# A change to a kernel

A Trainium2 kernel in raw Bass. Each change is traced through the code before it is run; then its result is given, and at the end why.

## The inputs

From the reference program:

~~~python
kernel_name = 'mk_cond_seq_d2_seqx_r4_04b5e0'
~~~

The reference program's inputs, by name, type and shape:

~~~text
x: float32 [2, 1024, 256]
cond_1024: float32 [2, 256]
mask_BxS_bk1: bool [2, 1024]
L0_cond_qkv_w: float32 [768, 256]
L0_cond_qkv_b: float32 [768]
L0_cond_proj_w: float32 [256, 256]
L0_cond_proj_b: float32 [256]
L0_cond_fc1_w: float32 [1024, 256]
L0_cond_fc1_b: float32 [1024]
L0_cond_fc2_w: float32 [256, 1024]
L0_cond_fc2_b: float32 [256]
L0_cond_ada_w: float32 [1536, 256]
L0_cond_ada_b: float32 [1536]
L1_cond_ln_g: float32 [256]
L1_cond_ln_b: float32 [256]
L1_cond_Wg: float32 [256, 256]
L1_cond_bg: float32 [256]
L1_cond_Wb: float32 [256, 256]
L1_cond_bb: float32 [256]
L1_cond_Wqkv: float32 [768, 256]
L1_cond_bqkv: float32 [768]
L1_cond_Wp: float32 [256, 256]
L1_cond_bp: float32 [256]
L1_cond_W1: float32 [1024, 256]
L1_cond_b1: float32 [1024]
L1_cond_W2: float32 [256, 1024]
L1_cond_b2: float32 [256]
~~~

## The kernel

This version passes the check below. Parts that the changes do not touch are left out, as marked.

~~~python
import math
from contextlib import ExitStack
import concourse.bass as bass
from concourse import mybir
ALU = mybir.AluOpType
ACT = mybir.ActivationFunctionType
AX = mybir.AxisListType
F32 = mybir.dt.float32
BF16 = mybir.dt.bfloat16
U8 = mybir.dt.uint8
P = 128
B, N, C = 2, 1024, 256
H, HD = 16, 16
MLP = 4 * C
TT = N // P
CC = C // P
HG = 4
GROUPS = H // HG
QW = 512
QH = N // QW
TQ = QW // P
KT = N // P
ITEMS = GROUPS * QH
STEPS = ITEMS * KT
FC = MLP // P
TB = 4
BW = N // TB
LAYERS = 2
UNITS = LAYERS * B
EPS = (1e-6, 1e-5)
GELU_SCALE = (2.0 / math.pi) ** 0.5
GELU_CUBE = 0.044715
MASKED = -float(2 ** 30)
PARTS_Q = (0, 0, 0, 1, 1, 2)
PARTS_K = (0, 1, 2, 0, 1, 0)
ROW_MASK = len(PARTS_Q) * HD
ROW_MAX = ROW_MASK + 1
ROWS = ROW_MAX + 3
NA, NM, NJ = 2, 3, 2
LEAD = 12
VW = HD + 1
CW = 32
SLOTS = 3
COLS = dict(qk0=0, qk1=4, fc1=8, mod=16, lng=28, lnb=30)
NCOLS = 32
ROWV = ("v0", "v1", "proj0", "proj1", "fc2", "gate_msa", "gate_mlp", "gamma", "beta", "ln_g", "ln_b")
def schedule():
    plan = []
    def norm(u, k):
        return [[("stats", u, k, 0)], [("stats", u, k, 1)],
                *[[("xn", u, k, th)] + [("lnT", u, k, th, cc) for cc in range(CC)] for th in range(2)]]
    def before(u):
        return [*norm(u, 0), *[[("qk", u, j), ("qk", u, j + 4)] for j in range(4)], [("bias_in", u, 0)]]
    def after(u):
        def half(th):
            return [[("opT", u, th, cc) for cc in range(CC)], [("proj", u, t) for t in range(4 * th, 4 * th + 4)]]
        if u >= B:
            return [x for th in range(2) for x in (*half(th), [("stats", u, 1, th)] + [("fin", u, t) for t in range(4 * th, 4 * th + 4)])]
        n = norm(u, 1)
        steps = [*half(0), n[0], *half(1), *n[1:]]
        steps[-1].append(("bias_in", u, 1))
        for tb in range(TB):
            f = [("fc1", u, tb, k) for k in range(4)]
            g = [("tanh", u, tb, k) for k in range(4)]
            o = [("gelu", u, tb, k) for k in range(4)]
            steps += [[f[0]], [g[0], f[1]], [o[0], g[1]], [f[2], o[1]], [g[2], f[3]], [o[2], g[3]], [o[3]],
                      [("fc2", u, tb, 0), ("fc2", u, tb, 1)]]
        return steps
    def maxima(step, k):
        u, i, m = step // STEPS, step // KT % ITEMS, 4 * (step % KT) + k
        if u >= UNITS:
            return []
        return [("smax", u, i, m)] + ([("neg", u, i)] if m == 4 * KT - 1 else [])
    def max_rows(step):
        u, i = step // STEPS, step // KT % ITEMS
        return [("mrow", u, i)] if step % KT == KT - 1 and 0 <= u < UNITS else []
    first = before(0)
    plan += first[0] + first[1] + [("mod", 0)] + first[2]
    plan += [("qk", 0, 0), ("qk", 0, 4), *first[3], ("qk", 0, 1), ("qk", 0, 5), ("load", 0, 0), ("load", 0, 1)]
    plan += [("qk", 0, j) for j in (2, 6)] + [("v", 0, t) for t in range(4)] + [("qk", 0, j) for j in (3, 7)]
    plan += [("v", 0, t) for t in range(4, TT)] + [("load", 0, 2)]
    side = [[("mod", 1)], *[[("rows", b, k)] for b in range(B) for k in range(2)]] + [[x] for y in before(1)[:-1] for x in y]
    for step in range(LEAD):
        for k in range(4):
            plan += maxima(step, k)
# ... lines 86 to 88 left out
    for steps in side:
        plan += steps
    for u in range(UNITS):
        last = u == UNITS - 1
        side = [[], []] + (after(u - 1) if u > 0 else [])
        if 0 < u < UNITS - 1:
            stats0, stats1, xn0, xn1, qk0, *qks = before(u + 1)
            side[-4] += stats0
            side[-2] += xn0
            side += [stats1 + qk0, xn1, *qks]
        if u == 0:
            side += [[("rows", b, k)] for b in range(B) for k in (2, 3)] + [[("bias_in", b, 0)] for b in range(B)]
        if last:
            end = after(u)
            side += [[]] * (7 * KT + 2 - len(side)) + end[:3]
        for i in range(ITEMS):
            for s in range(KT):
                step = u * STEPS + i * KT + s + LEAD
# ... lines 107 to 125 left out
                    plan.append(("load", u, 2))
                if (i, s) == (2, 1):
                    plan.append(("load", u, 3))
                if (i, s) == (5, 5) and not last:
                    plan.append(("load", u + 1, 0))
                if (i, s) == (6, 1) and not last:
                    plan.append(("load", u + 1, 1))
        assert not side, len(side)
    plan += [("pv", u, ITEMS - 1, KT - 1), ("evac", u, ITEMS - 1), ("oT", u, ITEMS - 1)]
    for steps in end[3:]:
        plan += steps
    return plan
def taker(e):
    kind = e[0]
    if kind in ("mod", "rows", "v", "oT", "proj", "fc2"):
        return "dve"
    if kind == "qk":
        return "dve" if e[1] // B == 0 and e[2] < 4 else "act"
    if kind in ("lnT", "mrow", "opT", "fc1"):
        return "act"
    return None
def splitter(e):
    return "dve" if e[1:] in ((0, 4), (0, 5)) else "pool"
def build(nc, x, cT, mask, adaT, WgT, WbT, qkvT0, qkvT1, projT0, projT1, fc1T, fc2T, cols, rows, out):
    plan = schedule()
# ... lines 151 to 157 left out
    counts = {}
    seen = {}
    for e in plan:
        seen[e[0]] = seen.get(e[0], 0) + 1
        counts[e] = seen[e[0]]
    scratch = nc.dram_tensor("qk_parts", (2, 2, 3, C, N), BF16, kind="Internal").ap()
    mask_rows = nc.dram_tensor("mask_rows", (3, 2, N), BF16, kind="Internal").ap()
    with ExitStack() as ctx:
        def sb(name, shape, dt=F32):
            return ctx.enter_context(nc.sbuf_tensor(name, shape, dt))
        def bank(name):
            return ctx.enter_context(nc.psum_tensor(name, [P, 512], F32))
        def sem(name):
            return ctx.enter_context(nc.semaphore(name))
        xs = sb("xs", [P, B * TT, C])
        xn = sb("xn", [P, 4, C])
        stat = sb("stat", [P, TT, 6])
        mv = sb("mv", [P, TT, 2])
        rstd = sb("rstd", [P, 2, TT])
# ... lines 177 to 180 left out
        qs = [sb(f"qs{i}", [P, HG, N], BF16) for i in range(SLOTS)]
        ks = [sb(f"ks{i}", [P, HG, N], BF16) for i in range(SLOTS)]
        va = sb("va", [P, KT, H, VW])
        prob = sb("prob", [P, 2, HG, QW])
# ... lines 185 to 193 left out
        ge = sb("ge", [P, FC, BW])
# ... lines 195 to 201 left out
        gate = sb("gate", [P, B, 4, C])
# ... lines 203 to 205 left out
        cs = sb("cs", [P, CC, B])
        sig = sb("sig", [P, 2, CC, B])
        sc = sb("sc", [P, CC, B])
# ... lines 209 to 215 left out
        scB = gef[:, 1024:1536].rearrange("p (k b n) -> p k b n", k=CC, b=B)
        cB = gef[:, 1536:2048].rearrange("p (k b n) -> p k b n", k=CC, b=B)
# ... lines 218 to 220 left out
        A = [bank(f"A{i}") for i in range(NA)]
        acc = bank("acc")
        M = [bank(f"M{i}") for i in range(NM)]
        J = [bank(f"J{i}") for i in range(NJ)]
# ... lines 225 to 232 left out
        s_ones = [sem(f"s_ones{i}") for i in range(SLOTS)]
        s_act0 = sem("s_act0")
        s_dve0 = sem("s_dve0")
# ... lines 236 to 246 left out
        pool_self = sem("pool_self")
        stats_done = sem("stats_done")
        rstd_done = sem("rstd_done")
        xn_done = sem("xn_done")
        biased = sem("biased")
        parts_done = [sem(f"parts_done{i}") for i in range(2)]
        stored = [sem(f"stored{i}") for i in range(2)]
        loaded = [sem(f"loaded{i}") for i in range(SLOTS)]
        st_full = sem("st_full")
        exp_done = sem("exp_done")
# ... lines 257 to 259 left out
        mx_out = sem("mx_out")
# ... lines 261 to 264 left out
        tanh_done = sem("tanh_done")
        gelu_done = sem("gelu_done")
        fin_x = sem("fin_x")
        fin_out = sem("fin_out")
        s_out = [sem(f"s_out{k}") for k in range(4)]
        block = ctx.enter_context(nc.Block())
        def slot(u, g):
            return (u * GROUPS + g) % SLOTS
        def loads(u, g):
            return (u * GROUPS + g) // SLOTS + 1
        def item(u, i):
            return u * ITEMS + i
        def wait_bank(eng, e):
            n = jobs[e][0]
            if n >= NJ:
                _, w, c = jobs[order[n - NJ]]
                eng.wait_ge(job_out[w], c)
            return J[n % NJ]
        def job_ready(eng, e):
            eng.wait_ge(job_full, jobs[e][0] + 1)
            return J[jobs[e][0] % NJ]
        def job_taken(eng, e):
            _, w, c = jobs[e]
            eng.wait_ge(job_out[w], c)
        LOADS = 2 * len(PARTS_Q) + 2
        @block.sync
        def _(sp):
            def load_x(b, th):
                sp.dma_start(xs[:, b * TT + 4 * th:b * TT + 4 * th + 4, :],
                             x[b, th * 512:(th + 1) * 512].rearrange("(t p) c -> p t c", p=P)).then_inc(s_x[b][th], 16)
# ... lines 295 to 307 left out
            def store_parts(u, j):
                n = counts[("qk", u, j)]
                sp.wait_ge(parts_done[(n - 1) % 2], (n + 1) // 2)
                if u >= 2 and j == 0:
                    for g in range(GROUPS):
                        sp.wait_ge(loaded[slot(u - 2, g)], 16 * LOADS * loads(u - 2, g))
                side, cc, th = j // 4, j // 2 % 2, j % 2
                dst = scratch[u % 2, side, :, cc * P:(cc + 1) * P, th * 512:(th + 1) * 512]
                sp.dma_start(dst.rearrange("r c n -> c r n"), parts[:, (n - 1) % 2, :, :]).then_inc(stored[(n - 1) % 2], 16)
            def load_group(u, g):
                s = slot(u, g)
# ... lines 319 to 324 left out
                if n < SLOTS:
                    sp.wait_ge(s_ones[n], 1)
                if n >= SLOTS:
                    pu, pg = divmod(n - SLOTS, GROUPS)
                    sp.wait_ge(st_full, counts[("st", pu, 2 * pg + 1, 7, 3)])
                    sp.wait_ge(mx_full, counts[("smax", pu, 2 * pg + 1, 31)])
                rows_h = slice(g * HG * HD, (g + 1) * HG * HD)
                for dst, side, which in ((qs[s], 0, PARTS_Q), (ks[s], 1, PARTS_K)):
                    for r, part in enumerate(which):
                        sp.dma_start(dst[r * HD:(r + 1) * HD, :, :],
                                     scratch[u % 2, side, part, rows_h, :].rearrange("(h d) n -> d h n", d=HD)).then_inc(loaded[s], 16)
                kind = u if u < B else 2
                for side, dst in enumerate((qs[s], ks[s])):
                    sp.dma_start(dst[ROW_MASK:ROW_MASK + 1, :, :],
                                 mask_rows[kind:kind + 1, side:side + 1, :].to_broadcast([1, HG, N])).then_inc(loaded[s], 16)
            def put_max(u, i):
                e = ("mrow", u, i)
                job_taken(sp, e)
                s, qh = slot(u, i // 2), i % 2
                k = item(u, i) % 2
                for part in range(3):
                    sp.dma_start(qs[s][ROW_MAX + part:ROW_MAX + part + 1, :, qh * QW:(qh + 1) * QW],
                                 mrow[part * HG:(part + 1) * HG, k, :]).then_inc(mrow_in[k], 16)
# ... lines 348 to 363 left out
        def _(pe):
            def mod(part):
                if part == 0:
                    pe.wait_ge(s_dve0, 1)
                pe.wait_ge(s_ada[part], (16, 48)[part])
                bank_ = wait_bank(pe, ("mod", part))
                chunks = ([(wada, sc, m) for m in (0, 1, 2, 3)],
                          [(wada, sc, m) for m in (6, 7, 8, 9)] + [(wg, cs, 0), (wg, cs, 1), (wb, cs, 0), (wb, cs, 1)])[part]
                for n, (w, v, m) in enumerate(chunks):
                    for k in range(CC):
                        mm = pe.matmul(bank_[:, n * B:(n + 1) * B], w[:, k, m * P:(m + 1) * P], v[:, k, :],
                                       start=(k == 0), stop=(k == CC - 1))
                mm.then_inc(job_full, 1)
            def rows_(b, n):
                bank_ = wait_bank(pe, ("rows", b, n))
                w, v = ((wada[:, :, 2 * C:3 * C], scB), (wada[:, :, 5 * C:6 * C], scB), (wg, cB), (wb, cB))[n]
                for k in range(CC):
                    mm = pe.matmul(bank_[:, 0:C], v[:, k, b, :], w[:, k, :], start=(k == 0), stop=(k == CC - 1))
                mm.then_inc(job_full, 1)
            def lnT(e):
                _, u, k, th, cc = e
                bank_ = wait_bank(pe, e)
                pe.wait_ge(xn_done, 4 * counts[("xn", u, k, th)])
                for t in range(4):
                    mm = pe.transpose(bank_[:, t * P:(t + 1) * P], xn[:, t, cc * P:(cc + 1) * P], idf[:, :])
                mm.then_inc(job_full, 1)
            def qk(e):
                _, u, j = e
                side, cc, th = j // 4, j // 2 % 2, j % 2
                bank_ = wait_bank(pe, e)
                pe.wait_ge(s_w[f"qkv{u // B}"], 16)
                job_taken(pe, ("lnT", u, 0, th, CC - 1))
                for k in range(CC):
                    mm = pe.matmul(bank_[:, :], wqkv[u // B][:, k, side * C + cc * P:side * C + (cc + 1) * P],
                                   hT[:, k, th * 512:(th + 1) * 512], start=(k == 0), stop=(k == CC - 1))
                mm.then_inc(job_full, 1)
            def v(e):
                _, u, t = e
                bank_ = wait_bank(pe, e)
                for k in range(CC):
                    mm = pe.matmul(bank_[:, 0:C], hT[:, k, t * P:(t + 1) * P], wqkv[u // B][:, k, 2 * C:3 * C],
                                   start=(k == 0), stop=(k == CC - 1))
                mm.then_inc(job_full, 1)
            def smax(e):
                _, u, i, m = e
                n = counts[e]
                h, qt, kh = m // 8, m // 2 % 4, m % 2
                s, q0 = slot(u, i // 2), (i % 2) * QW + qt * P
                if m == 0:
                    pe.wait_ge(loaded[s], 16 * LOADS * loads(u, i // 2))
                if n > NM:
                    pe.wait_ge(mx_out, n - NM)
                pe.matmul(M[(n - 1) % NM][:, :], qs[s][0:ROW_MAX, h, q0:q0 + P], ks[s][0:ROW_MAX, h, kh * 512:(kh + 1) * 512],
                          start=True, stop=True).then_inc(mx_full, 1)
# ... lines 418 to 426 left out
            def st(e):
# ... lines 428 to 430 left out
                if s == 0 and h == 0:
                    k = item(u, i)
                    pe.wait_ge(mrow_in[k % 2], 48 * (k // 2 + 1))
                if n > NA:
                    pe.wait_ge(exp_done, n - NA)
                pe.matmul(A[(n - 1) % NA][:, :], ks[sl][0:ROWS, h, s * P:(s + 1) * P], qs[sl][0:ROWS, h, q0:q0 + QW],
                          start=True, stop=True).then_inc(st_full, 1)
            def pv(e):
                _, u, i, s = e
                n = counts[e]
                pe.wait_ge(exp_done, HG * n)
                if i == 0:
                    job_taken(pe, ("v", u, s))
                if s == 0:
                    if item(u, i) > 0:
                        pe.wait_ge(acc_out, item(u, i))
                    else:
                        pe.wait_ge(s_acc, 1)
                for h in range(HG):
                    mm = pe.matmul(acc[h * CW:h * CW + VW, :], va[:, s, (i // 2) * HG + h, :], prob[:, (n - 1) % 2, h, :],
                                   start=(s == 0), stop=(s == KT - 1), skip_group_check=True)
                mm.then_inc(pv_done, 1)
# ... lines 453 to 466 left out
            def proj(e):
                _, u, t = e
                bank_ = wait_bank(pe, e)
                pe.wait_ge(s_w[f"proj{u // B}"], 16)
                job_taken(pe, ("opT", u, t // 4, CC - 1))
                for k in range(CC):
                    mm = pe.matmul(bank_[:, 0:C], oT[:, k, t * P:(t + 1) * P], wproj[u // B][:, k, :],
                                   start=(k == 0), stop=(k == CC - 1))
                mm.then_inc(job_full, 1)
# ... lines 476 to 504 left out
        def _(act):
# ... lines 506 to 522 left out
            def qk(e):
                _, u, j = e
                n = counts[e]
                side, cc = j // 4, j // 2 % 2
                c0 = COLS[f"qk{u // B}"] + 2 * side + cc
                bank_ = job_ready(act, e)
                if n > 2:
                    act.wait_ge(parts_done[(n - 1) % 2], (n - 1) // 2)
                act.activation(qf[:, (n - 1) % 2, :], bank_[:, :], ACT.Identity, bias=col[:, c0:c0 + 1]).then_inc(job_act, 1)
            def mrow_(e):
                k = item(e[1], e[2])
                bank_ = job_ready(act, e)
                if k >= 2:
                    act.wait_ge(mrow_in[k % 2], 48 * (k // 2))
                act.activation(mrow[:, k % 2, :], bank_[0:3 * HG, :], ACT.Identity).then_inc(job_act, 1)
            def st(e):
                _, u, i, s, h = e
                n = counts[e]
                step = (n - 1) // HG
                act.wait_ge(st_full, n)
                if step >= 2:
                    act.wait_ge(pv_done, step - 1)
                act.activation(prob[:, step % 2, h, :], A[(n - 1) % NA][:, :], ACT.Exp).then_inc(exp_done, 1)
            def evac(e):
                n = item(e[1], e[2])
                act.wait_ge(pv_done, KT * (n + 1))
                if n >= 2:
                    job_taken(act, ("oT", *divmod(n - 2, ITEMS)))
                act.activation(oraw[:, n % 2, :], acc[:, :], ACT.Identity).then_inc(acc_out, 1)
            def opT(e):
                _, u, th, cc = e
                bank_ = job_ready(act, e)
                act.activation(oT[:, cc, th * 512:(th + 1) * 512], bank_[:, :], ACT.Identity).then_inc(job_act, 1)
# ... lines 556 to 570 left out
            def tanh(e):
                n = counts[e]
                g = gi[:, (n - 1) % 2, :, :]
                act.wait_ge(cube_done, n)
                act.activation(g, g, ACT.Tanh, scale=GELU_SCALE).then_inc(tanh_done, 1)
# ... lines 576 to 582 left out
        def _(dve):
            own = [0]
            def link(ins):
                own[0] += 1
                ins.then_inc(dve_self, 1)
                dve.wait_ge(dve_self, own[0])
            R = {n: row[:, k, :] for k, n in enumerate(ROWV)}
            for s in range(1, SLOTS):
                dve.memset(ks[s][ROW_MASK:ROWS, :, :], 1.0).then_inc(s_ones[s], 1)
            dve.wait_ge(s_act0, 1)
            link(dve.tensor_scalar(sig[:, 1, :, :], sig[:, 0, :, :], 1.0, None, ALU.add))
            link(dve.reciprocal(sig[:, 0, :, :], sig[:, 1, :, :]))
            link(dve.tensor_tensor(sc[:, :, :], cs[:, :, :], sig[:, 0, :, :], ALU.mult))
            dve.tensor_copy(scB, sc[:, :, :].rearrange("p k (b o) -> p k b o", o=1).to_broadcast([P, CC, B, P]))
            dve.tensor_copy(cB, cs[:, :, :].rearrange("p k (b o) -> p k b o", o=1).to_broadcast([P, CC, B, P])).then_inc(s_dve0, 1)
            def mask_():
                dve.wait_ge(s_small, 32)
                link(dve.tensor_scalar(vq[:, :, :], m8, float(HD) ** -0.5, None, ALU.mult))
                dve.wait_ge(s_mk, 2)
                dve.tensor_copy(mk[0:B, 0, :], mk8)
                dve.tensor_scalar(mk[0:B, 1, :], mk8, -1.0, -MASKED, ALU.add, ALU.mult).then_inc(s_mask, 1)
                dve.memset(acc[:, :], 0.0).then_inc(s_acc, 1)
            def mod(part):
                bank_ = job_ready(dve, ("mod", part))
                m = slice(4 * part, 4 + 8 * part)
                w = m.stop - m.start
                bias = col[:, COLS["mod"] + m.start:COLS["mod"] + m.stop].rearrange("p (n o) -> p n o", o=1).to_broadcast([P, w, B])
                dve.tensor_tensor(modc[:, m, :], bank_[:, 0:w * B].rearrange("p (n b) -> p n b", b=B), bias, ALU.add).then_inc(job_dve, 1)
                dve.wait_ge(job_dve, jobs[("mod", part)][2])
                i = dve.tensor_scalar(modc[:, 4 * part + 2:4 * part + 4, :], modc[:, 4 * part + 2:4 * part + 4, :], 1.0, None, ALU.add)
                if part == 0:
                    i.then_inc(s_modc, 1)
                else:
                    for cc in range(CC):
                        g, b_ = (col[:, COLS[n] + cc:COLS[n] + cc + 1] for n in ("lng", "lnb"))
                        dve.tensor_scalar(l1c[:, cc, :], modc[:, 8 + cc, :], g, None, ALU.mult)
                        link(dve.tensor_scalar(l1c[:, 2 + cc, :], modc[:, 8 + cc, :], b_, None, ALU.mult))
                    dve.tensor_tensor(l1c[:, 2:4, :], l1c[:, 2:4, :], modc[:, 10:12, :], ALU.add).then_inc(s_modc, 1)
            def rows_(b, n):
                e = ("rows", b, n)
                bank_ = job_ready(dve, e)
                dve.wait_ge(s_row, 16)
                name = ("gate_msa", "gate_mlp", "gamma", "beta")[n]
                dve.tensor_tensor(gate[:, b, n, :], bank_[:, 0:C], R[name], ALU.add).then_inc(job_dve, 1)
                dve.wait_ge(job_dve, jobs[e][2])
                if n < 2:
                    link(dve.tensor_tensor(gbias[:, b, n, :], gate[:, b, n, :], R[("proj0", "fc2")[n]], ALU.mult))
                if n == 1:
                    link(dve.tensor_scalar(gate[:, b, n, :], gate[:, b, n, :], 0.5, None, ALU.mult))
                if n == 3:
                    link(dve.tensor_tensor(tmp[:, 0, :], gate[:, b, 2, :], R["ln_b"], ALU.mult))
                    link(dve.tensor_tensor(gate[:, b, 3, :], gate[:, b, 3, :], tmp[:, 0, :], ALU.add))
                    i = dve.tensor_tensor(gate[:, b, 2, :], gate[:, b, 2, :], R["ln_g"], ALU.mult)
                    link(i)
                    if b == B - 1:
                        dve.memset(rec[:, :, :, :], 0.0).then_inc(s_rows, 1)
            def stats(e):
                _, u, k, th = e
                b = u % B
                if k == 0 and u < B:
                    dve.wait_ge(s_x[b][th], 16)
                for t in range(4 * th, 4 * th + 4):
                    i = dve.bn_stats(stat[:, t, :], xs[:, b * TT + t, :])
                link(i)
                for t in range(4 * th, 4 * th + 4):
                    i = dve.bn_aggr(mv[:, t, :], stat[:, t, :])
                i.then_inc(stats_done, 1)
                dve.wait_ge(stats_done, counts[e])
# ... lines 651 to 664 left out
            def qk(e):
                _, u, j = e
                n = counts[e]
                cc, th = j // 2 % 2, j % 2
                c0 = COLS["qk0"] + cc
                bank_ = job_ready(dve, e)
                if n > 2:
                    dve.wait_ge(parts_done[(n - 1) % 2], (n - 1) // 2)
                dve.scalar_tensor_tensor(out=qf[:, (n - 1) % 2, :], in0=bank_[:, :], scalar=col[:, c0:c0 + 1],
                                         in1=vq[:, u, th * 512:(th + 1) * 512], op0=ALU.add, op1=ALU.mult).then_inc(job_dve, 1)
            def split(e):
                n = counts[e]
                k = (n - 1) % 2
                job_taken(dve, e)
                if n > 2:
                    dve.wait_ge(stored[k], 16 * ((n - 1) // 2))
                f = qf[:, k, :]
                link(dve.tensor_scalar(parts[:, k, 0, :], f, 1.0, 0.0, ALU.mult, ALU.add))
                link(dve.tensor_tensor(f, f, parts[:, k, 0, :], ALU.subtract))
                link(dve.tensor_scalar(parts[:, k, 1, :], f, 1.0, 0.0, ALU.mult, ALU.add))
                dve.tensor_tensor(parts[:, k, 2, :], f, parts[:, k, 1, :], ALU.subtract).then_inc(parts_done[k], 1)
# ... lines 686 to 694 left out
            def smax(e):
                _, u, i, m = e
                n = counts[e]
                dve.wait_ge(mx_full, n)
                dve.tensor_reduce(mx[:, item(u, i) % 2, m // 2, m % 2:m % 2 + 1], M[(n - 1) % NM][:, :], AX.X, ALU.max).then_inc(mx_out, 1)
# ... lines 700 to 706 left out
            def oT_(e):
# ... lines 708 to 719 left out
                dve.tensor_tensor(dst, o[:, :, :, 0:HD], r.rearrange("p t (h o) -> p t h o", o=1).to_broadcast([P, TQ, HG, HD]),
                                  ALU.mult).then_inc(job_dve, 1)
            def residual(e, t, k):
                u = e[1]
                bank_ = job_ready(dve, e)
                xt = xs[:, (u % B) * TT + t, :]
                if k == 0 or t == 0:
                    dve.wait_ge(biased, counts[("bias_in", u, k)])
                if u < B:
                    link(dve.tensor_tensor(tmp[:, t % 2, :], bank_[:, 0:C], gate[:, u % B, k, :], ALU.mult))
                    dve.tensor_tensor(xt, tmp[:, t % 2, :], xt, ALU.add).then_inc(job_dve, 1)
                else:
                    dve.tensor_tensor(xt, bank_[:, 0:C], xt, ALU.add).then_inc(job_dve, 1)
# ... lines 733 to 741 left out
            def fin(e):
                _, u, t = e
                b = u % B
                k = t % 4
                n = counts[e]
                if t % 4 == 0:
                    dve.wait_ge(rstd_done, counts[("stats", u, 1, t // 4)])
                if n > 4:
                    dve.wait_ge(s_out[k], 16 * ((n - 1) // 4))
                    dve.wait_ge(fin_x, n - 4)
                link(dve.tensor_scalar(xn[:, k, :], xs[:, b * TT + t, :], mv[:, t, 0:1], rstd[:, 1, t:t + 1], ALU.subtract, ALU.mult))
                link(dve.tensor_tensor(xn[:, k, :], xn[:, k, :], gate[:, b, 2, :], ALU.mult))
                link(dve.tensor_tensor(xn[:, k, :], xn[:, k, :], gate[:, b, 3, :], ALU.add))
                dve.tensor_tensor(xn[:, k, :], xn[:, k, :], xs[:, b * TT + t, :], ALU.add).then_inc(fin_x, 1)
            does = dict(stats=stats, xn=xn_, v=v, smax=smax, neg=neg, oT=oT_, fin=fin, gelu=gelu)
            for e in plan:
                if e[0] == "mod":
# ... lines 759 to 769 left out
                        split(e)
                elif e[0] in does:
                    does[e[0]](e)
                    if e == ("xn", 0, 0, 0):
                        mask_()
        @block.gpsimd
        def _(pool):
            own = [0]
            def link(ins):
                own[0] += 1
                ins.then_inc(pool_self, 1)
                pool.wait_ge(pool_self, own[0])
# ... lines 782 to 792 left out
            pool.wait_ge(s_mk, 2)
            pool.memset(ks[0][ROW_MASK:ROWS, :, :], 1.0).then_inc(s_ones[0], 1)
            pool.wait_ge(s_ones[0], 1)
            link(pool.memset(va[:, :, :, HD:VW], 1.0))
            def stats(e):
                _, u, k, th = e
                ts = slice(4 * th, 4 * th + 4)
                pool.wait_ge(stats_done, counts[e])
                pool.wait_ge(s_const, 1)
                readers = [p for p in plan[:plan.index(e)] if p[0] == "fin" or p[0] == "xn" and p[3] == th]
                if readers and readers[-1][0] == "xn":
                    pool.wait_ge(xn_done, 4 * counts[readers[-1]])
                elif readers:
                    pool.wait_ge(fin_x, counts[readers[-1]])
                link(pool.tensor_scalar(rstd[:, 0, ts], mv[:, ts, 1], EPS[u // B], 1.0, ALU.add, ALU.mult))
                pool.tensor_tensor(rstd[:, 1, ts], rstd[:, 0, ts], power[:, ts], ALU.pow).then_inc(rstd_done, 1)
            def split(e):
                n = counts[e]
                k = (n - 1) % 2
                job_taken(pool, e)
                if n > 2:
                    pool.wait_ge(stored[k], 16 * ((n - 1) // 2))
                f = qf[:, k, :]
                link(pool.tensor_scalar(parts[:, k, 0, :], f, 1.0, 0.0, ALU.mult, ALU.add))
                link(pool.tensor_tensor(f, f, parts[:, k, 0, :], ALU.subtract))
                link(pool.tensor_scalar(parts[:, k, 1, :], f, 1.0, 0.0, ALU.mult, ALU.add))
                pool.tensor_tensor(parts[:, k, 2, :], f, parts[:, k, 1, :], ALU.subtract).then_inc(parts_done[k], 1)
            def neg(e):
# ... lines 821 to 828 left out
                link(pool.tensor_scalar(mpart[:, k, 1, :], f, 1.0, 0.0, ALU.mult, ALU.add))
                pool.tensor_tensor(mpart[:, k, 2, :], f, mpart[:, k, 1, :], ALU.subtract).then_inc(mpart_done, 1)
            def bias_in(e):
                _, u, k = e
                pool.wait_ge(xn_done, 4 * counts[("xn", u, k, 1)])
                if u == 0 and k == 0:
                    pool.wait_ge(s_rows, 1)
                bias = gbias[:, u % B, k, :] if u < B else row[:, ROWV.index("proj1"), :]
                for t in range(TT):
                    xt = xs[:, (u % B) * TT + t, :]
                    i = pool.tensor_tensor(xt, xt, bias, ALU.add)
                i.then_inc(biased, 1)
            def fc1(e):
                _, u, tb, f2 = e
# ... lines 843 to 850 left out
                    does[e[0]](e)
                elif e[0] == "qk" and splitter(e) == "pool":
                    split(e)
def kernel(**inputs):
    import numpy as np
    import concourse.bacc as bacc
    from concourse.bass_utils import run_bass_kernel_spmd
    a = {n: np.asarray(v) for n, v in inputs.items()}
    def t(w):
        return np.ascontiguousarray(w.T)
    def chunks(v):
        return v.reshape(-1, P).T
    w1 = a["L1_cond_Wqkv"].reshape(C, 3, C).transpose(1, 0, 2).reshape(3 * C, C)
    b1 = a["L1_cond_bqkv"].reshape(C, 3).T.reshape(3 * C)
    b0, ada = a["L0_cond_qkv_b"], a["L0_cond_ada_b"].reshape(6, C)
    cols = np.concatenate([
        chunks(b0[:2 * C]), chunks(b1[:2 * C]), chunks(a["L0_cond_fc1_b"]),
        chunks(ada[0]), chunks(ada[1]), chunks(ada[3]), chunks(ada[4]), chunks(a["L1_cond_bg"]), chunks(a["L1_cond_bb"]),
        chunks(a["L1_cond_ln_g"]), chunks(a["L1_cond_ln_b"])], axis=1)
    rows = np.stack([b0[2 * C:], b1[2 * C:], a["L0_cond_proj_b"], a["L1_cond_bp"], a["L0_cond_fc2_b"], ada[2], ada[5],
                     a["L1_cond_bg"], a["L1_cond_bb"], a["L1_cond_ln_g"], a["L1_cond_ln_b"]])
    arrays = {
        "x": a["x"], "cT": t(a["cond_1024"]), "mask": a["mask_BxS_bk1"],
        "adaT": t(a["L0_cond_ada_w"]), "WgT": t(a["L1_cond_Wg"]), "WbT": t(a["L1_cond_Wb"]),
        "qkvT0": t(a["L0_cond_qkv_w"]), "qkvT1": t(w1), "projT0": t(a["L0_cond_proj_w"]), "projT1": t(a["L1_cond_Wp"]),
        "fc1T": t(a["L0_cond_fc1_w"]), "fc2T": t(a["L0_cond_fc2_w"]), "cols": cols, "rows": rows,
    }
    arrays = {f"in_{n}": np.ascontiguousarray(v) for n, v in arrays.items()}
    nc = bacc.Bacc("TRN2", target_bir_lowering=False, num_devices=1)
    args = [nc.dram_tensor(n, v.shape, mybir.dt.from_np(v.dtype), kind="ExternalInput").ap() for n, v in arrays.items()]
    args.append(nc.dram_tensor("out_0", (B, N, C), F32, kind="ExternalOutput").ap())
    build(nc, *args)
    r = run_bass_kernel_spmd(nc, [arrays], core_ids=[0])
    return r.results[0]["out_0"]
~~~

## The check

Each version is built for the chip and then run in the instruction-level simulator with its race detector on. The run must end, and the outputs must be finite and agree with the reference within bounds. A version can fail by a data race, a semaphore race, a deadlock, NaN or inf, wrong values, a read of memory that it has not written, or a refusal by the build. The simulator fills memory that was never written with NaN and refuses most reads of bytes that still belong to an earlier tile.

## Change 1, to the kernel above

~~~diff
--- before.py
+++ after.py
@@ -31,9 +31,8 @@
 GELU_SCALE = (2.0 / math.pi) ** 0.5
 GELU_CUBE = 0.044715
 MASKED = -float(2 ** 30)
-PARTS_Q = (0, 0, 0, 1, 1, 2)
-PARTS_K = (0, 1, 2, 0, 1, 0)
-ROW_MASK = len(PARTS_Q) * HD
+BLOCKS = (3, 2, 1)
+ROW_MASK = sum(BLOCKS) * HD
 ROW_MAX = ROW_MASK + 1
 ROWS = ROW_MAX + 3
 NA, NM, NJ = 2, 3, 2
@@ -47,24 +46,31 @@
 def schedule():
     plan = []
     def norm(u, k):
-        return [[("stats", u, k, 0)], [("stats", u, k, 1)],
-                *[[("xn", u, k, th)] + [("lnT", u, k, th, cc) for cc in range(CC)] for th in range(2)]]
-    def before(u):
-        return [*norm(u, 0), *[[("qk", u, j), ("qk", u, j + 4)] for j in range(4)], [("bias_in", u, 0)]]
+        return [[("stats", u, k, th)] for th in range(2)] + [
+            x for th in range(2) for x in ([("xn", u, k, th)], [("lnT", u, k, th, cc) for cc in range(CC)])]
+    def qk(u, j):
+        return [("qk", u, j), ("qk", u, j + 4)]
     def after(u):
         def half(th):
-            return [[("opT", u, th, cc) for cc in range(CC)], [("proj", u, t) for t in range(4 * th, 4 * th + 4)]]
+            t = 4 * th
+            return [[("opT", u, th, cc) for cc in range(CC)], [("proj", u, t), ("proj", u, t + 1)],
+                    [("proj", u, t + 2), ("proj", u, t + 3)]]
         if u >= B:
-            return [x for th in range(2) for x in (*half(th), [("stats", u, 1, th)] + [("fin", u, t) for t in range(4 * th, 4 * th + 4)])]
-        n = norm(u, 1)
-        steps = [*half(0), n[0], *half(1), *n[1:]]
-        steps[-1].append(("bias_in", u, 1))
+            return [x for th in range(2) for x in (
+                *half(th), [("stats", u, 1, th)], [("fin", u, 4 * th), ("fin", u, 4 * th + 1)],
+                [("fin", u, 4 * th + 2), ("fin", u, 4 * th + 3)])]
+        stats0, stats1, xn0, lnT0, xn1, lnT1 = norm(u, 1)
+        a0, a1 = half(0), half(1)
+        steps = [*a0, stats0 + a1[0], a1[1], xn0 + a1[2], lnT0 + [("bias_in", u, 1, 0)] + stats1]
         for tb in range(TB):
             f = [("fc1", u, tb, k) for k in range(4)]
             g = [("tanh", u, tb, k) for k in range(4)]
             o = [("gelu", u, tb, k) for k in range(4)]
             steps += [[f[0]], [g[0], f[1]], [o[0], g[1]], [f[2], o[1]], [g[2], f[3]], [o[2], g[3]], [o[3]],
                       [("fc2", u, tb, 0), ("fc2", u, tb, 1)]]
+        n = len(steps) - 8 * TB
+        steps[n + 1] += xn1 + [("bias_in", u, 1, 1)]
+        steps[n + 2] += lnT1
         return steps
     def maxima(step, k):
         u, i, m = step // STEPS, step // KT % ITEMS, 4 * (step % KT) + k
@@ -74,12 +80,16 @@
     def max_rows(step):
         u, i = step // STEPS, step // KT % ITEMS
         return [("mrow", u, i)] if step % KT == KT - 1 and 0 <= u < UNITS else []
-    first = before(0)
-    plan += first[0] + first[1] + [("mod", 0)] + first[2]
-    plan += [("qk", 0, 0), ("qk", 0, 4), *first[3], ("qk", 0, 1), ("qk", 0, 5), ("load", 0, 0), ("load", 0, 1)]
-    plan += [("qk", 0, j) for j in (2, 6)] + [("v", 0, t) for t in range(4)] + [("qk", 0, j) for j in (3, 7)]
-    plan += [("v", 0, t) for t in range(4, TT)] + [("load", 0, 2)]
-    side = [[("mod", 1)], *[[("rows", b, k)] for b in range(B) for k in range(2)]] + [[x] for y in before(1)[:-1] for x in y]
+    stats0, stats1, xn0, lnT0, xn1, lnT1 = norm(0, 0)
+    plan += [*stats0, ("silu",), *stats1, *xn0, ("mod", 0), *lnT0, ("quarter",), *xn1, *lnT1, ("mask",)]
+    plan += [*qk(0, 0), *qk(0, 1), ("load", 0, 0), ("load", 0, 1)]
+    stats0, stats1, xn0, lnT0, xn1, lnT1 = norm(1, 0)
+    plan += [*qk(0, 2), *stats0, *[("v", 0, t) for t in range(4)], *qk(0, 3), *stats1, *[("v", 0, t) for t in range(4, TT)]]
+    plan += [*xn0, ("load", 0, 2)]
+    side = [lnT0, xn1, [("qk", 1, 0)], lnT1, [("qk", 1, 4)], [("mod", 1)]]
+    rows = [[("rows", b, k)] for b in range(B) for k in range(2)]
+    for j in (1, 5, 2, 6, 3, 7):
+        side += [[("qk", 1, j)], rows.pop(0) if rows else []]
     for step in range(LEAD):
         for k in range(4):
             plan += maxima(step, k)
@@ -91,16 +101,19 @@
     for u in range(UNITS):
         last = u == UNITS - 1
         side = [[], []] + (after(u - 1) if u > 0 else [])
+        if u == 0:
+            side += [[("rows", b, k)] for b in range(B) for k in (2, 3)]
+            side += [[("bias_in", b, 0, th)] for b in range(B) for th in range(2)]
         if 0 < u < UNITS - 1:
-            stats0, stats1, xn0, xn1, qk0, *qks = before(u + 1)
-            side[-4] += stats0
-            side[-2] += xn0
-            side += [stats1 + qk0, xn1, *qks]
-        if u == 0:
-            side += [[("rows", b, k)] for b in range(B) for k in (2, 3)] + [[("bias_in", b, 0)] for b in range(B)]
+            stats0, stats1, xn0, lnT0, xn1, lnT1 = norm(u + 1, 0)
+            side[-5] += stats0
+            side[-3] += xn0
+            side[-2] += lnT0
+            side += [stats1 + qk(u + 1, 0), xn1, lnT1, qk(u + 1, 1), [], qk(u + 1, 2), [], qk(u + 1, 3)]
+            side += [[("bias_in", u + 1, 0, th)] for th in range(2)]
         if last:
             end = after(u)
-            side += [[]] * (7 * KT + 2 - len(side)) + end[:3]
+            side += [[]] * (7 * KT + 2 - len(side)) + end[:6]
         for i in range(ITEMS):
             for s in range(KT):
                 step = u * STEPS + i * KT + s + LEAD
@@ -126,13 +139,13 @@
                     plan.append(("load", u, 2))
                 if (i, s) == (2, 1):
                     plan.append(("load", u, 3))
-                if (i, s) == (5, 5) and not last:
+                if (i, s) == (5, 6) and not last:
                     plan.append(("load", u + 1, 0))
                 if (i, s) == (6, 1) and not last:
                     plan.append(("load", u + 1, 1))
         assert not side, len(side)
     plan += [("pv", u, ITEMS - 1, KT - 1), ("evac", u, ITEMS - 1), ("oT", u, ITEMS - 1)]
-    for steps in end[3:]:
+    for steps in end[6:]:
         plan += steps
     return plan
 def taker(e):
@@ -265,13 +278,24 @@
         tanh_done = sem("tanh_done")
         gelu_done = sem("gelu_done")
         fin_x = sem("fin_x")
-        fin_out = sem("fin_out")
+        x_beta = sem("x_beta")
         s_out = [sem(f"s_out{k}") for k in range(4)]
         block = ctx.enter_context(nc.Block())
+        late = counts[("st", UNITS - 1, *divmod(STEPS - LEAD, KT), 0)]
+        st_banks = {n: A[(n - 1) % NA] if n < late else (A + M)[(n - late) % (NA + NM)] for n in range(1, HG * STEPS * UNITS + 1)}
+        def st_before(n):
+            return next((m for m in range(n - 1, max(0, n - 9), -1) if st_banks[m] is st_banks[n]), None)
         def slot(u, g):
             return (u * GROUPS + g) % SLOTS
+        def kind(u):
+            return u if u < B else 2
+        def new_mask(u, g):
+            n = u * GROUPS + g
+            return n < SLOTS or kind((n - SLOTS) // GROUPS) != kind(u)
         def loads(u, g):
-            return (u * GROUPS + g) // SLOTS + 1
+            n = u * GROUPS + g
+            before = loads(*divmod(n - SLOTS, GROUPS)) if n >= SLOTS else 0
+            return before + 2 * len(BLOCKS) + (2 if new_mask(u, g) else 0)
         def item(u, i):
             return u * ITEMS + i
         def wait_bank(eng, e):
@@ -286,7 +310,6 @@
         def job_taken(eng, e):
             _, w, c = jobs[e]
             eng.wait_ge(job_out[w], c)
-        LOADS = 2 * len(PARTS_Q) + 2
         @block.sync
         def _(sp):
             def load_x(b, th):
@@ -310,7 +333,7 @@
                 sp.wait_ge(parts_done[(n - 1) % 2], (n + 1) // 2)
                 if u >= 2 and j == 0:
                     for g in range(GROUPS):
-                        sp.wait_ge(loaded[slot(u - 2, g)], 16 * LOADS * loads(u - 2, g))
+                        sp.wait_ge(loaded[slot(u - 2, g)], 16 * loads(u - 2, g))
                 side, cc, th = j // 4, j // 2 % 2, j % 2
                 dst = scratch[u % 2, side, :, cc * P:(cc + 1) * P, th * 512:(th + 1) * 512]
                 sp.dma_start(dst.rearrange("r c n -> c r n"), parts[:, (n - 1) % 2, :, :]).then_inc(stored[(n - 1) % 2], 16)
@@ -328,15 +351,19 @@
                     pu, pg = divmod(n - SLOTS, GROUPS)
                     sp.wait_ge(st_full, counts[("st", pu, 2 * pg + 1, 7, 3)])
                     sp.wait_ge(mx_full, counts[("smax", pu, 2 * pg + 1, 31)])
-                rows_h = slice(g * HG * HD, (g + 1) * HG * HD)
-                for dst, side, which in ((qs[s], 0, PARTS_Q), (ks[s], 1, PARTS_K)):
-                    for r, part in enumerate(which):
-                        sp.dma_start(dst[r * HD:(r + 1) * HD, :, :],
-                                     scratch[u % 2, side, part, rows_h, :].rearrange("(h d) n -> d h n", d=HD)).then_inc(loaded[s], 16)
-                kind = u if u < B else 2
-                for side, dst in enumerate((qs[s], ks[s])):
-                    sp.dma_start(dst[ROW_MASK:ROW_MASK + 1, :, :],
-                                 mask_rows[kind:kind + 1, side:side + 1, :].to_broadcast([1, HG, N])).then_inc(loaded[s], 16)
+                group = slice(g * HG * HD, (g + 1) * HG * HD)
+                r0 = 0
+                for r, w in enumerate(BLOCKS):
+                    q = scratch[u % 2, 0, r:r + 1, group, :].rearrange("r (d h) n -> d r (h n)", d=HD)
+                    k = scratch[u % 2, 1, 0:w, group, :].rearrange("r (d h) n -> d r (h n)", d=HD)
+                    for dst, src in ((qs[s], q.to_broadcast([HD, w, HG * N])), (ks[s], k)):
+                        sp.dma_start(dst[r0:r0 + w * HD, :, :].rearrange("p h n -> p (h n)"), src).then_inc(loaded[s], 16)
+                    r0 += w * HD
+                if new_mask(u, g):
+                    m = kind(u)
+                    for side, dst in enumerate((qs[s], ks[s])):
+                        sp.dma_start(dst[ROW_MASK:ROW_MASK + 1, :, :],
+                                     mask_rows[m:m + 1, side:side + 1, :].to_broadcast([1, HG, N])).then_inc(loaded[s], 16)
             def put_max(u, i):
                 e = ("mrow", u, i)
                 job_taken(sp, e)
@@ -376,6 +403,7 @@
                 mm.then_inc(job_full, 1)
             def rows_(b, n):
                 bank_ = wait_bank(pe, ("rows", b, n))
+                pe.wait_ge(s_dve0, 2)
                 w, v = ((wada[:, :, 2 * C:3 * C], scB), (wada[:, :, 5 * C:6 * C], scB), (wg, cB), (wb, cB))[n]
                 for k in range(CC):
                     mm = pe.matmul(bank_[:, 0:C], v[:, k, b, :], w[:, k, :], start=(k == 0), stop=(k == CC - 1))
@@ -410,7 +438,7 @@
                 h, qt, kh = m // 8, m // 2 % 4, m % 2
                 s, q0 = slot(u, i // 2), (i % 2) * QW + qt * P
                 if m == 0:
-                    pe.wait_ge(loaded[s], 16 * LOADS * loads(u, i // 2))
+                    pe.wait_ge(loaded[s], 16 * loads(u, i // 2))
                 if n > NM:
                     pe.wait_ge(mx_out, n - NM)
                 pe.matmul(M[(n - 1) % NM][:, :], qs[s][0:ROW_MAX, h, q0:q0 + P], ks[s][0:ROW_MAX, h, kh * 512:(kh + 1) * 512],
@@ -431,9 +459,11 @@
                 if s == 0 and h == 0:
                     k = item(u, i)
                     pe.wait_ge(mrow_in[k % 2], 48 * (k // 2 + 1))
-                if n > NA:
-                    pe.wait_ge(exp_done, n - NA)
-                pe.matmul(A[(n - 1) % NA][:, :], ks[sl][0:ROWS, h, s * P:(s + 1) * P], qs[sl][0:ROWS, h, q0:q0 + QW],
+                if (m := st_before(n)) is not None:
+                    pe.wait_ge(exp_done, m)
+                if n == late:
+                    pe.wait_ge(mx_out, 4 * STEPS * UNITS)
+                pe.matmul(st_banks[n][:, :], ks[sl][0:ROWS, h, s * P:(s + 1) * P], qs[sl][0:ROWS, h, q0:q0 + QW],
                           start=True, stop=True).then_inc(st_full, 1)
             def pv(e):
                 _, u, i, s = e
@@ -542,7 +572,7 @@
                 act.wait_ge(st_full, n)
                 if step >= 2:
                     act.wait_ge(pv_done, step - 1)
-                act.activation(prob[:, step % 2, h, :], A[(n - 1) % NA][:, :], ACT.Exp).then_inc(exp_done, 1)
+                act.activation(prob[:, step % 2, h, :], st_banks[n][:, :], ACT.Exp).then_inc(exp_done, 1)
             def evac(e):
                 n = item(e[1], e[2])
                 act.wait_ge(pv_done, KT * (n + 1))
@@ -587,20 +617,20 @@
                 ins.then_inc(dve_self, 1)
                 dve.wait_ge(dve_self, own[0])
             R = {n: row[:, k, :] for k, n in enumerate(ROWV)}
-            for s in range(1, SLOTS):
-                dve.memset(ks[s][ROW_MASK:ROWS, :, :], 1.0).then_inc(s_ones[s], 1)
-            dve.wait_ge(s_act0, 1)
-            link(dve.tensor_scalar(sig[:, 1, :, :], sig[:, 0, :, :], 1.0, None, ALU.add))
-            link(dve.reciprocal(sig[:, 0, :, :], sig[:, 1, :, :]))
-            link(dve.tensor_tensor(sc[:, :, :], cs[:, :, :], sig[:, 0, :, :], ALU.mult))
-            dve.tensor_copy(scB, sc[:, :, :].rearrange("p k (b o) -> p k b o", o=1).to_broadcast([P, CC, B, P]))
-            dve.tensor_copy(cB, cs[:, :, :].rearrange("p k (b o) -> p k b o", o=1).to_broadcast([P, CC, B, P])).then_inc(s_dve0, 1)
-            def mask_():
+            def silu():
+                dve.wait_ge(s_act0, 1)
+                link(dve.tensor_scalar(sig[:, 1, :, :], sig[:, 0, :, :], 1.0, None, ALU.add))
+                link(dve.reciprocal(sig[:, 0, :, :], sig[:, 1, :, :]))
+                dve.tensor_tensor(sc[:, :, :], cs[:, :, :], sig[:, 0, :, :], ALU.mult).then_inc(s_dve0, 1)
+            def quarter():
                 dve.wait_ge(s_small, 32)
                 link(dve.tensor_scalar(vq[:, :, :], m8, float(HD) ** -0.5, None, ALU.mult))
+            def mask_():
                 dve.wait_ge(s_mk, 2)
                 dve.tensor_copy(mk[0:B, 0, :], mk8)
                 dve.tensor_scalar(mk[0:B, 1, :], mk8, -1.0, -MASKED, ALU.add, ALU.mult).then_inc(s_mask, 1)
+                dve.tensor_copy(scB, sc[:, :, :].rearrange("p k (b o) -> p k b o", o=1).to_broadcast([P, CC, B, P]))
+                dve.tensor_copy(cB, cs[:, :, :].rearrange("p k (b o) -> p k b o", o=1).to_broadcast([P, CC, B, P])).then_inc(s_dve0, 1)
                 dve.memset(acc[:, :], 0.0).then_inc(s_acc, 1)
             def mod(part):
                 bank_ = job_ready(dve, ("mod", part))
@@ -723,8 +753,8 @@
                 u = e[1]
                 bank_ = job_ready(dve, e)
                 xt = xs[:, (u % B) * TT + t, :]
-                if k == 0 or t == 0:
-                    dve.wait_ge(biased, counts[("bias_in", u, k)])
+                if t % 4 == 0:
+                    dve.wait_ge(biased, counts[("bias_in", u, k, t // 4)])
                 if u < B:
                     link(dve.tensor_tensor(tmp[:, t % 2, :], bank_[:, 0:C], gate[:, u % B, k, :], ALU.mult))
                     dve.tensor_tensor(xt, tmp[:, t % 2, :], xt, ALU.add).then_inc(job_dve, 1)
@@ -744,15 +774,17 @@
                 b = u % B
                 k = t % 4
                 n = counts[e]
-                if t % 4 == 0:
-                    dve.wait_ge(rstd_done, counts[("stats", u, 1, t // 4)])
                 if n > 4:
                     dve.wait_ge(s_out[k], 16 * ((n - 1) // 4))
                     dve.wait_ge(fin_x, n - 4)
-                link(dve.tensor_scalar(xn[:, k, :], xs[:, b * TT + t, :], mv[:, t, 0:1], rstd[:, 1, t:t + 1], ALU.subtract, ALU.mult))
-                link(dve.tensor_tensor(xn[:, k, :], xn[:, k, :], gate[:, b, 2, :], ALU.mult))
-                link(dve.tensor_tensor(xn[:, k, :], xn[:, k, :], gate[:, b, 3, :], ALU.add))
-                dve.tensor_tensor(xn[:, k, :], xn[:, k, :], xs[:, b * TT + t, :], ALU.add).then_inc(fin_x, 1)
+                link(dve.scalar_tensor_tensor(out=xn[:, k, :], in0=xs[:, b * TT + t, :], scalar=mv[:, t, 0:1], in1=gate[:, b, 2, :],
+                                              op0=ALU.subtract, op1=ALU.mult))
+                if t % 4 == 0:
+                    dve.wait_ge(rstd_done, counts[("stats", u, 1, t // 4)])
+                dve.wait_ge(x_beta, (u - B) * TT + t + 1)
+                dve.scalar_tensor_tensor(out=xn[:, k, :], in0=xn[:, k, :], scalar=rstd[:, 1, t:t + 1], in1=ge[:, t, :],
+                                         op0=ALU.mult, op1=ALU.add).then_inc(fin_x, 1)
+            first = dict(silu=silu, quarter=quarter, mask=mask_)
             does = dict(stats=stats, xn=xn_, v=v, smax=smax, neg=neg, oT=oT_, fin=fin, gelu=gelu)
             for e in plan:
                 if e[0] == "mod":
@@ -770,8 +802,8 @@
                         split(e)
                 elif e[0] in does:
                     does[e[0]](e)
-                    if e == ("xn", 0, 0, 0):
-                        mask_()
+                elif e[0] in first:
+                    first[e[0]]()
         @block.gpsimd
         def _(pool):
             own = [0]
@@ -793,19 +825,30 @@
             pool.wait_ge(s_mk, 2)
             pool.memset(ks[0][ROW_MASK:ROWS, :, :], 1.0).then_inc(s_ones[0], 1)
             pool.wait_ge(s_ones[0], 1)
+            def ones():
+                pool.wait_ge(rstd_done, counts[("stats", 0, 0, 1)])
+                for s in range(1, SLOTS):
+                    pool.memset(ks[s][ROW_MASK:ROWS, :, :], 1.0).then_inc(s_ones[s], 1)
+                    pool.wait_ge(s_ones[s], 1)
             link(pool.memset(va[:, :, :, HD:VW], 1.0))
             def stats(e):
                 _, u, k, th = e
                 ts = slice(4 * th, 4 * th + 4)
                 pool.wait_ge(stats_done, counts[e])
                 pool.wait_ge(s_const, 1)
-                readers = [p for p in plan[:plan.index(e)] if p[0] == "fin" or p[0] == "xn" and p[3] == th]
+                readers = [p for p in plan[:plan.index(e)] if p[0] == "fin" and p[2] // 4 == th or p[0] == "xn" and p[3] == th]
                 if readers and readers[-1][0] == "xn":
                     pool.wait_ge(xn_done, 4 * counts[readers[-1]])
                 elif readers:
                     pool.wait_ge(fin_x, counts[readers[-1]])
                 link(pool.tensor_scalar(rstd[:, 0, ts], mv[:, ts, 1], EPS[u // B], 1.0, ALU.add, ALU.mult))
                 pool.tensor_tensor(rstd[:, 1, ts], rstd[:, 0, ts], power[:, ts], ALU.pow).then_inc(rstd_done, 1)
+            def proj(e):
+                _, u, t = e
+                job_taken(pool, e)
+                if u > B:
+                    pool.wait_ge(fin_x, counts[("fin", u - 1, t)])
+                pool.tensor_tensor(ge[:, t, :], xs[:, (u % B) * TT + t, :], gate[:, u % B, 3, :], ALU.add).then_inc(x_beta, 1)
             def split(e):
                 n = counts[e]
                 k = (n - 1) % 2
@@ -829,12 +872,12 @@
                 link(pool.tensor_scalar(mpart[:, k, 1, :], f, 1.0, 0.0, ALU.mult, ALU.add))
                 pool.tensor_tensor(mpart[:, k, 2, :], f, mpart[:, k, 1, :], ALU.subtract).then_inc(mpart_done, 1)
             def bias_in(e):
-                _, u, k = e
-                pool.wait_ge(xn_done, 4 * counts[("xn", u, k, 1)])
+                _, u, k, th = e
+                pool.wait_ge(xn_done, 4 * counts[("xn", u, k, th)])
                 if u == 0 and k == 0:
                     pool.wait_ge(s_rows, 1)
                 bias = gbias[:, u % B, k, :] if u < B else row[:, ROWV.index("proj1"), :]
-                for t in range(TT):
+                for t in range(4 * th, 4 * th + 4):
                     xt = xs[:, (u % B) * TT + t, :]
                     i = pool.tensor_tensor(xt, xt, bias, ALU.add)
                 i.then_inc(biased, 1)
@@ -851,6 +894,10 @@
                     does[e[0]](e)
                 elif e[0] == "qk" and splitter(e) == "pool":
                     split(e)
+                elif e[0] == "quarter":
+                    ones()
+                elif e[0] == "proj" and e[1] >= B:
+                    proj(e)
 def kernel(**inputs):
     import numpy as np
     import concourse.bacc as bacc
@@ -860,11 +907,15 @@
         return np.ascontiguousarray(w.T)
     def chunks(v):
         return v.reshape(-1, P).T
+    def by_group(w):
+        return w.reshape(-1, GROUPS, HG, HD).transpose(0, 1, 3, 2).reshape(-1, C)
+    def grouped(w):
+        return np.concatenate([by_group(w[:, :C]), by_group(w[:, C:2 * C]), w[:, 2 * C:]], axis=1)
     w1 = a["L1_cond_Wqkv"].reshape(C, 3, C).transpose(1, 0, 2).reshape(3 * C, C)
     b1 = a["L1_cond_bqkv"].reshape(C, 3).T.reshape(3 * C)
     b0, ada = a["L0_cond_qkv_b"], a["L0_cond_ada_b"].reshape(6, C)
     cols = np.concatenate([
-        chunks(b0[:2 * C]), chunks(b1[:2 * C]), chunks(a["L0_cond_fc1_b"]),
+        chunks(grouped(b0[None])[0, :2 * C]), chunks(grouped(b1[None])[0, :2 * C]), chunks(a["L0_cond_fc1_b"]),
         chunks(ada[0]), chunks(ada[1]), chunks(ada[3]), chunks(ada[4]), chunks(a["L1_cond_bg"]), chunks(a["L1_cond_bb"]),
         chunks(a["L1_cond_ln_g"]), chunks(a["L1_cond_ln_b"])], axis=1)
     rows = np.stack([b0[2 * C:], b1[2 * C:], a["L0_cond_proj_b"], a["L1_cond_bp"], a["L0_cond_fc2_b"], ada[2], ada[5],
@@ -872,7 +923,7 @@
     arrays = {
         "x": a["x"], "cT": t(a["cond_1024"]), "mask": a["mask_BxS_bk1"],
         "adaT": t(a["L0_cond_ada_w"]), "WgT": t(a["L1_cond_Wg"]), "WbT": t(a["L1_cond_Wb"]),
-        "qkvT0": t(a["L0_cond_qkv_w"]), "qkvT1": t(w1), "projT0": t(a["L0_cond_proj_w"]), "projT1": t(a["L1_cond_Wp"]),
+        "qkvT0": grouped(t(a["L0_cond_qkv_w"])), "qkvT1": grouped(t(w1)), "projT0": t(a["L0_cond_proj_w"]), "projT1": t(a["L1_cond_Wp"]),
         "fc1T": t(a["L0_cond_fc1_w"]), "fc2T": t(a["L0_cond_fc2_w"]), "cols": cols, "rows": rows,
     }
     arrays = {f"in_{n}": np.ascontiguousarray(v) for n, v in arrays.items()}
~~~

### Trace

**Step 1, the hunks in order.**
- Constants: `BLOCKS = (3, 2, 1)` replaces the two part lists; `ROW_MASK` stays 96, `ROWS` 100.
- `schedule`: `norm` splits xn from lnT, `half` has three steps, `bias_in` gains `th`, and `("silu",)`, `("quarter",)`, `("mask",)` are new events.
- Preamble and side lists reordered; `load (u+1, 0)` moves from (5,5) to (5,6).
- Semaphores: `fin_out` out, `x_beta` in. New `late`, `st_banks`, `st_before` touch banks A and M.
- `kind`, `new_mask`, a recursive `loads`; `LOADS` gone. `load_group` uses six block DMAs, and the mask DMAs become conditional.
- PE `rows_` waits `s_dve0` 2; `st` and its Exp use `st_banks`.
- DVE: silu, quarter and mask split; the ks memsets leave; the residual wait changes; `fin` is rewritten.
- Pool: `ones`, `proj` into `ge`, `stats` readers, `bias_in` by halves.
- Host: q/k columns and biases permuted by `grouped`.

**Step 2, block rows.** For r=0, `q` is `[16,1,4096]` broadcast to `[16,3,4096]`, and `k` is `[16,3,4096]`. The destination is `dst[0:48]` viewed as `[48,4096]`. Flat order puts (d, part) on row 3d+part. Do q and k agree? Both use the order d, then part, so row 3d+j pairs q part 0 with k part j. r=1 covers rows 48..79 with k parts 0,1; r=2 covers rows 80..95 with k part 0. The six pairs equal the old `PARTS_Q`/`PARTS_K` pairs.

Shapes of the two sides differ. `put_max`, in this kernel, copies `[4,512]` into `[1,4,512]`, so the builder accepts equal element counts with other dims. The destination's later dim stays inside a partition, which the Trainium skill's DMA rule requires; only dim 0 steps partitions. The source is DRAM and may repeat elements. Runs are long, far below 65,535 descriptors.

**Step 3, host permutation.** The source reads channel g*64 + d*4 + h. `by_group` reshapes (G,HG,HD) and transposes to (G,HD,HG), giving exactly that. Weight columns for q and k, and both biases, are permuted; v is not. `vq` varies by token only. Group g remains in chunk cc = g//2, so the stores it depends on are the same. This agrees.

**Step 4, load counts.** With n = 4u+g: n=0..2 give 8 each. n=3 follows n=0, kind 0, so +6 = 14. n=4,5,6 follow unit 0 loads, kind 1: +8. n=7 follows n=4: +6. n=8,9,10 change to kind 2: +8. n=11..15: +6. `load_group` increments 16 for each of six DMAs plus two under the same `new_mask`, so the waits match. Is the skipped mask row still intact? Block loads end at row 95, `put_max` starts at 97, and the ones memset precedes the slot's first load through `s_ones`. Intact. All waits take the full total, which the skill requires for DMA counts.

**Step 5, late score banks.** `divmod(52, 8)` is (6,4), so for regular order `late` = 4*(192+52)+1 = 977. n=976 uses A1 and 975 uses A0. n=977 takes A0 and waits `exp_done` 975; 978 takes A1 and waits 976; 979..981 take M0..M2, where `st_before` is None; 982 takes A0 and waits 977. Who frees M? At 977 PE waits `mx_out` 1024, and total maxima are 4*64*4 = 1024, each incremented by the DVE reduce that reads M. Can the wait hang? Maxima run twelve steps ahead: loop position (6,3) gives step 255, the last with u < 4. A score at (6,4) emitted in its own trip follows it; the emitting lines are left out. n=1,2 give None and n=3 waits 1. ACT reads `st_banks[n]` too, after `st_full` n.

**Step 6, startup.** `silu` increments `s_dve0` to 1 after `sc`; PE `mod` waits 1. Part 1's `cs` was loaded before ACT produced `s_act0`. `mask_` copies `scB`, `cB` and increments to 2; `rows_` waits 2. Does the copy read `sc` stale? Linked DVE work such as `quarter` and the xn/stats chain lies between, and DVE is strict FIFO. `quarter` finishes `vq` before `qk(0,0)`. Does the later mask hang SP? Before, mask followed stats 0 and 1, `mod` 0 and xn 0; the extra dependency is lnT0 through xn1, which takes PE work already fed by xn 0. Nothing printed adds an SP transfer to that chain. `ones` on Pool waits its own `rstd_done` 2, already issued, then sets `s_ones[1]` and `[2]`; partition start 96 is unchanged. `taker` of the new one-element events returns None without indexing.

**Step 7, side lists.** `after(u<B)` has 7+32 = 39 steps; with two blanks, 41. At one step per trip, entries run: stats1+qk0 at 41, xn1 42, lnT1 43, qk1 44, qk2 46, qk3 48, bias 49 and 50. `load (u+1,0)` at trip 46 needs cc=0, j = 0,1,4,5, all queued by 44. Last unit: 14 entries, padded to 58, plus 6 = 64, so `assert not side` holds.

stats0 of unit u+1 is added at `side[-5]`, inside tb=3, while fc2 of tb 0 and 1 already updated tiles 0..3. stats1 follows the last fc2. lnT0 of u+1 at `side[-2]` overwrites hT columns 0..511; fc1 of tb 3 reads 768..1023, and PE's earlier reads precede the transposes in program order.

lnT1(u,1) now falls after fc1 of tb 0. Those columns serve tb 2 and 3 from n+16. Whether PE's fc1 waits on the needed half or on both is in left-out lines; a wait on half 1 at tb 0 would hang. The printed `qk` waits per `th`; fc1 cannot be decided.

**Step 8, bias halves.** `biased` counts bias_in events in Pool's plan order. `residual` waits at t = 0 and 4 for its half, and DVE order covers the other tiles. bias_in(u,1,0) follows xn0 and waits `xn_done`; it touches tiles 0..3 only, whose statistics have been read. bias_in(u,1,1) follows xn1 at n+1, long before fc2 of t=4.

**Step 9, fin.** Old: ((x−mean)·rstd)·g2 + g3 + x. New: ((x−mean)·g2)·rstd + (x+g3). Same value. Pool writes `ge[:, t, :]`; `ge` is `[128, 8, 256]`, f32, so t 0..7 and C fit. Who last used `ge`? fc2 of unit 1, whose matmuls DVE evacuated before its proj(2,t) increment; Pool waits that increment, which also covers the residual write of `xs`. `x_beta` order: proj(2,0..7) gives 1..8, proj(3,0..7) 9..16, and `fin` waits (u−2)*8+t+1. Reuse by unit 3 waits `fin_x` of fin(2,t), earlier in plan, so no cycle. All Pool operands are SBUF. `mv` is complete through `stats_done`; `rstd` is waited before the second instruction at t%4==0. Pool's narrowed reader list still names the last reader of the same half. `xn` reuse keeps `s_out` and `fin_x`.

**Step 10, weighing.** No fault follows from the printed lines. The riskiest new access is the late score writes into M, closed by `pe.wait_ge(mx_out, 4 * STEPS * UNITS)`; next is Pool's `ge`, closed by `job_taken(pool, e)`. The remaining doubt is the unseen fc1 wait against the later lnT1. The forecast is that the version passes.

Verdict before the run: it passes the check (chance of passing: 82 in 100).

### Result

The version passed the check.

## Why change 1 passed

A near version failed with a data race:

~~~text
RaceCondition: Serialization hazard (Pool instruction with Q7 core 6 writing SBUF partitions 96-111 then Pool instruction with Q7 core 0 writing SBUF partitions 96-111): the earlier instruction is Pool instruction #17 and engine Pool is only synchronized with Pool instructions through #16 when the current instruction issues; two Q7 cores both reading, or both writing, the same 16 SBUF partitions at the same time can corrupt data and hang the Pool engine (seen on trn2 hardware). Make the Pool engine wait for the earlier instruction's completion before it issues the current one.
Earlier instruction:
[cut]
~~~

From that version to this one:

~~~diff
--- before.py
+++ after.py
@@ -827,4 +827,5 @@
             pool.wait_ge(s_ones[0], 1)
             def ones():
+                pool.wait_ge(rstd_done, counts[("stats", 0, 0, 1)])
                 for s in range(1, SLOTS):
                     pool.memset(ks[s][ROW_MASK:ROWS, :, :], 1.0).then_inc(s_ones[s], 1)
~~~

The change moves the memsets of `ks[1]` and `ks[2]` from DVE to Pool. They start at partition 96, so Q7 core 0 serves 96-111. A Pool instruction over all 128 partitions gives those partitions to core 6.

The rule comes from the message: two Q7 cores must not both write the same 16 partitions at once. The Trainium skill's GPSIMD page supplies the reason: a core starts its share of the next Pool instruction as soon as its own share is done, so queue order alone does not separate different cores.

`ones()` runs at `("quarter",)`, after both stats events. The last printed Pool work before it is the `ALU.pow` instruction, which increments `rstd_done` without `link`; the `tensor_scalar` before it is linked. `pool.wait_ge(rstd_done, counts[("stats", 0, 0, 1)])`, value 2, makes Pool wait for its completion.

The near version lacks only that line. Its message has Pool synchronized through #16 while #17, with core 6 on 96-111, is open against core 0. #17 is likely that `pow` and the later write the first memset; the message names neither. `pool.wait_ge(s_ones[s], 1)`, in both versions, covers what follows each memset. Before the change these two memsets ran on DVE, which has no Q7 cores.

On a chip. No chip run of this version is shown, and a pass in the simulator leaves that open.

The trace in hindsight. Step 6 reads the deciding wait, `rstd_done` 2, but treats it only as a possible hang, noting "partition start 96 is unchanged". It never asks which Q7 core serves partition 96, so the real risk is unclosed, and step 10 ranks the M banks and `ge` as riskiest instead.

Step 7 is false in "lnT1(u,1) now falls after fc1 of tb 0": `steps[n + 2] += lnT1` follows fc1 k=0 and k=1 (n, n+1) but precedes k=2 and k=3 (n+3, n+4).

The fc1 wait in step 7 and the emission of scores and maxima in step 5 rested on left-out lines; the pass settles both against a hang in the simulator.

To carry over. When a memset starting at a nonzero partition moves to GpSimd, work out which Q7 core serves each 16 partitions in it and in the neighbouring Pool instructions, and look for a completion wait wherever different cores write the same ones.
